# Adjacency splitting moved from two slots ahead to three, with a deeper hi/lo ring, a shifted row-sum schedule and a smaller DMA scratch

A Trainium2 kernel in raw Bass, reviewed for correctness before it was run.

## The reference

~~~python
import numpy as np
import jax
import jax.numpy as jnp
def _softmax(x, axis=-1):
    return jax.nn.softmax(x, axis=axis)
def _gelu(x):
    return jax.nn.gelu(x, approximate=True)
def _silu(x):
    return jax.nn.silu(x)
def _sigmoid(x):
    return jax.nn.sigmoid(x)
def _layernorm(x, axis=-1, eps=1e-05):
    m = jnp.mean(x, axis=axis, keepdims=True)
    v = jnp.var(x, axis=axis, keepdims=True)
    return (x - m) / jnp.sqrt(v + eps)
def _scatter_add(tgt, idx, src, axis=0):
    return tgt.at[idx].add(src)
def _segment_sum(src, seg, n):
    return jax.ops.segment_sum(src, seg, n)
kernel_name = 'mk_adj_preln_d1_adj_r2_1dba7e'
def setup_inputs(seed: int=0):
    np.random.seed(seed)
    _w = jnp.asarray
    def _rec_inputs():
        import jax
        import jax.numpy as jnp
        _gk = jax.random.key(seed)
        x = -0.0002928 + 1 * jax.random.normal(jax.random.fold_in(_gk, 1), (4096, 256), jnp.float32)
        _a = jax.random.bernoulli(jax.random.fold_in(_gk, 2), 0.000488281, (4096, 4096))
        _a = jnp.logical_or(_a, jnp.swapaxes(_a, -1, -2))
        _a = jnp.logical_or(_a, jnp.eye(4096, dtype=bool))
        _af = _a.astype(jnp.float32)
        _af = _af * jax.random.uniform(jax.random.fold_in(_gk, 3), (4096, 4096), jnp.float32, 0.05, 1)
        adj = _af
        return (x, adj)
    x, adj = _rec_inputs()
    def _L0_gnn_setup():
        import jax, jax.numpy as jnp
        import numpy as np
        N = 4096
        DIN = 256
        DOUT = 256
        key = jax.random.key(seed)
        k1, k2, k3 = jax.random.split(key, 3)
        x = jax.random.normal(k1, (N, DIN), dtype=jnp.float32)
        adj = jax.random.uniform(k2, (N, N), dtype=jnp.float32)
        W = jax.random.normal(k3, (DIN, DOUT), dtype=jnp.float32) * (1.0 / np.sqrt(DIN))
        b = jnp.zeros((DOUT,), dtype=jnp.float32)
        return {'x': x, 'adj': adj, 'W': W, 'b': b}
    _L0_gnn_all = _L0_gnn_setup()
    _L0_gnn_in = {k: v for k, v in _L0_gnn_all.items() if k in ('W', 'b')}
    del _L0_gnn_all
    return {'x': x, 'adj': adj, 'L0_gnn_W': _L0_gnn_in['W'], 'L0_gnn_b': _L0_gnn_in['b']}
def reference(x, adj, L0_gnn_W, L0_gnn_b):
    import jax
    import jax.numpy as jnp
    def _L0_gnn_ref(x, adj, W, b):
        import jax, jax.numpy as jnp
        import numpy as np
        N = 4096
        DIN = 256
        DOUT = 256
        rowsum = adj.sum(axis=1)
        d_inv_sqrt = jnp.where(rowsum > 0, rowsum ** (-0.5), 0.0)
        normalized_adj = d_inv_sqrt[:, None] * adj * d_inv_sqrt[None, :]
        support = normalized_adj @ x
        out = support @ W + b
        return jax.nn.relu(out)
    h = jnp.maximum(_layernorm(x, axis=-1), 0.0)
    x = x + _L0_gnn_ref(h, adj, L0_gnn_W, L0_gnn_b)
    return x
_drawn_inputs = setup_inputs
def setup_inputs(seed=0):
    import zlib
    import numpy as np
    out = dict(_drawn_inputs(seed))
    spreads = {'L0_gnn_b': (0.0, 0.1)}
    factors = {}
    for name, (base, spread) in spreads.items():
        noise = np.random.default_rng([zlib.crc32(name.encode()), seed]).standard_normal(out[name].shape)
        drawn = base * np.exp(spread * noise) if base else spread * noise
        out[name] = jnp.asarray(drawn.astype(out[name].dtype))
    for name, factor in factors.items():
        out[name] = (out[name] * factor).astype(out[name].dtype)
    return out
~~~

## The kernel before

This version passed the check below.

~~~python
from contextlib import ExitStack
import numpy as np
import concourse.bass as bass
from concourse import mybir
ALU = mybir.AluOpType
ACT = mybir.ActivationFunctionType
F32 = mybir.dt.float32
F32R = mybir.dt.float32r
P = 128
DMA = 16
EPS = 1e-5
TINY = float(np.finfo(np.float32).tiny)
PW = 512
BW = PW // P
SLOT = 4
WIDTHS = [2] * 14 + [4]
NP = 8
NB = 32
STEPS = len(WIDTHS)
LAST = STEPS - 1
FIRST = [sum(WIDTHS[:k]) for k in range(STEPS)]
NARROW = [w == 2 for w in WIDTHS]
RAW = 7
AHEAD = 5
BY_VECTOR = [3, 4]
TURNED_IN = {5: 5, 6: 7, 7: 10}
LOADING = {k - 4 if c < 7 else k - 3: c for c, k in TURNED_IN.items()}
MEASURING = {k - 2: c for c, k in TURNED_IN.items()}
CENTRING = {k - 1: c for c, k in TURNED_IN.items()}
TURNING = {k: c for c, k in TURNED_IN.items()}
PROJECTING = {k + 1: c for c, k in TURNED_IN.items()}
HELD = 2
def panel_order(k):
    return list(range(HELD, NP)) + list(range(HELD)) if k == LAST else list(range(NP))
def slot_table():
    table = []
    for k, width in enumerate(WIDTHS):
        n = SLOT // width
        order = panel_order(k)
        for q in range(NP // n):
            table.append((k, q, order[q * n:(q + 1) * n]))
    return table
SLOTS = slot_table()
BASE = [next(g for g, slot in enumerate(SLOTS) if slot[0] == k) for k in range(STEPS)]
def nat_table():
    table, m = [], 2 * WIDTHS[0]
    for g in range(len(SLOTS)):
        end = min(2 * WIDTHS[0] + min(2 * (g + 1), g + 3) + max(0, g - 17) // 7, 2 * NB)
        table.append(range(m, end))
        m = end
    return table
NATS = nat_table()
def summed_in(j):
    return next((g for g in range(len(SLOTS)) if 2 * j + 1 in NATS[g]), 0)
def scale_slots():
    table = {}
    for g, (k, q, _) in enumerate(SLOTS):
        for m in NATS[g]:
            if m % 2 and m // 2 >= RAW * BW:
                last = BASE[LAST] - 1
                table.setdefault(min(g + 2, last), []).append(m // 2)
    return table
MADE = scale_slots()
def slot_done(g):
    k, q, panels = SLOTS[g]
    return NP * k + (q + 1) * len(panels) if g >= 0 else 0
def pieces(g):
    return sum(2 if NARROW[k] else 1 for k, _, _ in SLOTS[:g + 1]) if g >= 0 else 0
def at_least(eng, sem, value):
    if value > 0:
        eng.wait_ge(sem, value)
def build(nc, x, x_t, adj, adj_t, w, b, d_dram, out):
    N, D = adj.shape[0], w.shape[0]
    FD = D // P
    HALF = N // 2
    LN = 3
    LA = 4
    RING = 3
    ROT = 2
    LX = 4
    adj_rows = adj.rearrange("(p j) (c k) -> j c p k", p=P, k=HALF)
    with ExitStack() as ctx:
        def sb(name, shape, dt=F32):
            return ctx.enter_context(nc.sbuf_tensor(name, shape, dt))
        def ps(name, shape):
            return ctx.enter_context(nc.psum_tensor(name, shape, F32))
        def sem(name):
            return ctx.enter_context(nc.semaphore(name))
        w_sb = sb("w_sb", [P, FD, D])
        b_sb = sb("b_sb", [P, FD])
        ident = sb("ident", [P, P])
        minus_half = sb("minus_half", [P, BW])
        stats = sb("stats", [P, NB, 6])
        mean2 = sb("mean2", [P, BW])
        mean_dif = sb("mean_dif", [P, BW])
        mean_dif2 = sb("mean_dif2", [P, BW])
        m2 = sb("m2", [P, BW])
        m2_eps = sb("m2_eps", [P, BW])
        var = sb("var", [P, BW])
        minus_mean = sb("minus_mean", [P, NB])
        rstd = sb("rstd", [P, NB])
        part = sb("part", [P, NB, 2])
        row_sum = sb("row_sum", [P, NB])
        row_safe = sb("row_safe", [P, NB])
        row_pos = sb("row_pos", [P, NB])
        row_pow = sb("row_pow", [P, NB])
        d = sb("d", [P, NB])
        s = sb("s", [P, NB])
        G = sb("G", [P, NB, 2, D], F32R)
        acc = sb("acc", [P, NP - HELD, FD, PW])
        nat = [sb(f"nat{e}", [P, HALF]) for e in range(LN)]
        at = [sb(f"at{e}", [P, SLOT, PW]) for e in range(LA)]
        hi = [sb(f"hi{e}", [P, SLOT, PW], F32R) for e in range(RING)]
        lo = [sb(f"lo{e}", [P, SLOT, PW], F32R) for e in range(RING)]
        turned = [sb(f"turned{e}", [P, BW * D]) for e in range(2)]
        def hT(c):
            return turned[c % 2][:, :].rearrange("p (f r) -> p f r", r=PW)
        def hW(c):
            return turned[c % 2][:, :].rearrange("p (t f) -> p t f", f=D)
        def h(c):
            if c == AHEAD - 1:
                flat = acc[:, NP - HELD - 1, :, :].rearrange("p f r -> p (f r)")
            elif c < AHEAD:
                e = c % 2
                flat = at[2 + c // 2][:, 2 * e:2 * e + 2, :].rearrange("p a k -> p (a k)")
            else:
                flat = turned[c % 2][:, :]
            return flat.rearrange("p (t f) -> p t f", f=D)
        def d_row(i):
            n = HALF // PW
            return nat[i // n][:, i % n * PW:(i % n + 1) * PW]
        def x_out(pos):
            e = pos % LX
            flat = nat[2][:, e * BW * D:(e + 1) * BW * D] if e < 2 else turned[e - 2][:, :]
            return flat.rearrange("p (f r) -> p f r", r=PW)
        def total(pos):
            return acc[:, pos % (NP - HELD), :, :]
        held = [ps(f"held{e}", [P, FD, PW]) for e in range(HELD)]
        moved = [ps(f"moved{e}", [P, FD, PW]) for e in range(ROT)]
        x_landed = [sem(f"x_landed{e}") for e in range(AHEAD)]
        w_landed = sem("w_landed")
        b_landed = sem("b_landed")
        nat_landed = [sem(f"nat_landed{e}") for e in range(LN)]
        at_landed = [sem(f"at_landed{e}") for e in range(LA)]
        d_saved = sem("d_saved")
        d_row_landed = [sem(f"d_row_landed{e}") for e in range(2)]
        x_out_landed = [sem(f"x_out_landed{e}") for e in range(LX)]
        consts_made = sem("consts_made")
        x_first = sem("x_first")
        mean_first = sem("mean_first")
        stats_made = sem("stats_made")
        mean_ready = sem("mean_ready")
        rstd_ready = sem("rstd_ready")
        h_ready = sem("h_ready")
        h_turned = sem("h_turned")
        hT_ready = sem("hT_ready")
        hT_late = sem("hT_late")
        hW_done = sem("hW_done")
        hW_ready = sem("hW_ready")
        raw_hi_made = sem("raw_hi_made")
        raw_ready = sem("raw_ready")
        nat_summed = sem("nat_summed")
        s_ready = sem("s_ready")
        G_hi_made = sem("G_hi_made")
        G_ready = sem("G_ready")
        hi_ready = sem("hi_ready")
        lo_ready = sem("lo_ready")
        panel_done = sem("panel_done")
        half_done = sem("half_done")
        taken = sem("taken")
        scaled = sem("scaled")
        rectified = sem("rectified")
        out_ready = sem("out_ready")
        stored = [sem(f"stored{e}") for e in range(LX)]
        pool_step = sem("pool_step")
        uses = {}
        over = [None] * ROT
        def use(key, pair, signal, count):
            uses[key] = (pair, over[pair])
            over[pair] = (signal, count)
        def turned_signal(c):
            if c in BY_VECTOR:
                return hT_late, BY_VECTOR.index(c) + 1
            return hT_ready, c + 1 - sum(b < c for b in BY_VECTOR)
        for c in range(AHEAD):
            use(("turn", c), c % ROT, *turned_signal(c))
        use(("project", AHEAD - 1), AHEAD % ROT, raw_ready, AHEAD)
        gathered = 0
        for k in range(STEPS):
            for pos, i in enumerate(panel_order(k)):
                if i >= HELD:
                    use(("panel", k, i), gathered % ROT, taken, gathered + 1)
                    gathered += 1
                if pos == 0 and k in TURNING:
                    use(("turn", TURNING[k]), gathered % ROT, *turned_signal(TURNING[k]))
                if pos == 0 and k in PROJECTING:
                    c = PROJECTING[k]
                    signal, count = (raw_ready, c + 1) if c < RAW else (hW_ready, c - RAW + 1)
                    use(("project", c), gathered % ROT, signal, count)
        def pair_of(key):
            return moved[uses[key][0]]
        def chunk_product(c):
            return held[c % 2] if c < AHEAD - 1 else pair_of(("project", c))
        def G_count(j):
            return j - RAW * BW + 1
        block = ctx.enter_context(nc.Block())
        @block.sync
        def _(sp):
            def load_x(c):
                if c >= AHEAD:
                    sp.wait_ge(hW_done, c - 1)
                sp.dma_start(h(c), x[c]).then_inc(x_landed[c % AHEAD], DMA)
            def save_d():
                sp.wait_ge(s_ready, NB)
                sp.dma_start(d_dram, d[:, :]).then_inc(d_saved, DMA)
            def spread_d():
                sp.wait_ge(d_saved, DMA)
                row = d_dram.rearrange("p j -> (p j)").rearrange("(o r) -> o r", o=1)
                for e in range(2):
                    half = row[:, e * HALF:(e + 1) * HALF]
                    sp.dma_start(nat[e][:, :], half.to_broadcast([P, HALF])).then_inc(d_row_landed[e], DMA)
            def load_nat(m):
                at_least(sp, nat_summed, m - LN + 1)
                sp.dma_start(nat[m % LN][:, :], adj_rows[m // 2, m % 2]).then_inc(nat_landed[m % LN], DMA)
            def load_slot(g):
                if g in (2, 3):
                    sp.wait_ge(h_turned, 2 * (g - 1))
                at_least(sp, lo_ready, pieces(g - LA))
                sp.dma_start(at[g % LA][:, :, :], adj_t[g]).then_inc(at_landed[g % LA], DMA)
            half = BW // 2
            sp.dma_start(h(0)[:, 0:half, :], x[0][:, 0:half, :]).then_inc(x_first, DMA)
            sp.dma_start(h(0)[:, half:BW, :], x[0][:, half:BW, :]).then_inc(x_landed[0], DMA)
            load_x(1)
            sp.dma_start(w_sb[:, :, :], w.rearrange("(f p) n -> p f n", p=P)).then_inc(w_landed, DMA)
            load_x(2)
            load_x(3)
            for m in range(2 * WIDTHS[0]):
                load_nat(m)
                if m == 1:
                    load_x(4)
            load_slot(0)
            load_slot(1)
            load_slot(2)
            sp.dma_start(b_sb[:, :], b).then_inc(b_landed, DMA)
            order = panel_order(LAST)
            for g, (k, q, _) in enumerate(SLOTS):
                if k == LAST and q == 1:
                    sp.wait_ge(nat_summed, 2 * NB)
                    sp.wait_ge(G_ready, G_count(NB - 1))
                    for pos in range(LX):
                        sp.dma_start(x_out(pos), x_t[order[pos]]).then_inc(x_out_landed[pos], DMA)
                if g == BASE[LAST]:
                    spread_d()
                if q == 0 and k in LOADING:
                    load_x(LOADING[k])
                for m in NATS[g]:
                    load_nat(m)
                if g + 3 < len(SLOTS):
                    load_slot(g + 3)
                if g == BASE[LAST] - 1:
                    save_d()
            for pos in range(NP - 1):
                sp.wait_ge(out_ready, pos + 1)
                sp.dma_start(out[order[pos]], x_out(pos)).then_inc(stored[pos % LX], DMA)
                if pos + LX < NP:
                    sp.wait_ge(stored[pos % LX], DMA * (pos // LX + 1))
                    sp.dma_start(x_out(pos), x_t[order[pos + LX]]).then_inc(x_out_landed[pos % LX], DMA)
            for f in range(FD):
                sp.wait_ge(out_ready, NP + f)
                sp.dma_start(out[order[NP - 1], :, f, :],
                             x_out(NP - 1)[:, f, :]).then_inc(stored[(NP - 1) % LX], DMA)
            for e in range(LX):
                pieces_stored = len(range(e, NP, LX)) + (FD - 1 if e == (NP - 1) % LX else 0)
                sp.wait_ge(stored[e], DMA * pieces_stored)
        @block.scalar
        def _(act):
            def sum_nat(m):
                act.wait_ge(nat_landed[m % LN], DMA * (m // LN + 1))
                nc.scalar.activation(nat[m % LN][:, :], nat[m % LN][:, :], ACT.Copy,
                                     accum_out=part[:, m // 2, m % 2:m % 2 + 1]).then_inc(nat_summed, 1)
            def round_slot(g):
                k = SLOTS[g][0]
                act.wait_ge(at_landed[g % LA], DMA * (g // LA + 1))
                at_least(act, panel_done, slot_done(g - RING))
                if not NARROW[k]:
                    nc.scalar.copy(hi[g % RING][:, :, :], at[g % LA][:, :, :]).then_inc(hi_ready, 1)
                    return
                for c in range(2):
                    j = FIRST[k] + c
                    act.wait_ge(s_ready, j + 1)
                    nc.scalar.activation(hi[g % RING][:, 2 * c:2 * c + 2, :], at[g % LA][:, 2 * c:2 * c + 2, :],
                                         ACT.Copy, scale=s[:, j:j + 1]).then_inc(hi_ready, 1)
            def take_turned(c):
                act.wait_ge(h_turned, c + 1)
                if 2 <= c < AHEAD:
                    act.wait_ge(hW_done, c - 1)
                nc.scalar.copy(hT(c), pair_of(("turn", c))[:, :, :]).then_inc(hT_ready, 1)
            def round_raw(c):
                act.wait_ge(hW_done, c + 1)
                nc.scalar.copy(G[:, BW * c:BW * (c + 1), 0, :],
                               chunk_product(c)[:, :, :].rearrange("p a (t f) -> p (a t) f", f=D)
                               ).then_inc(raw_hi_made, 1)
            def take_product(c):
                act.wait_ge(hW_done, c + 1)
                nc.scalar.copy(hW(c), chunk_product(c)[:, :, :].rearrange("p a (t f) -> p (a t) f", f=D)
                               ).then_inc(hW_ready, 1)
            def rectify(pos, f):
                act.wait_ge(scaled, FD * pos + f + 1)
                nc.scalar.activation(total(pos)[:, f, :], total(pos)[:, f, :], ACT.Relu,
                                     bias=b_sb[:, f:f + 1]).then_inc(rectified, 1)
            take_turned(0)
            sum_nat(0)
            take_turned(1)
            round_raw(0)
            take_turned(2)
            sum_nat(1)
            sum_nat(2)
            round_raw(1)
            sum_nat(3)
            round_raw(2)
            round_slot(0)
            round_raw(3)
            round_slot(1)
            round_raw(4)
            for g, (k, q, _) in enumerate(SLOTS):
                ahead = g + 2 < len(SLOTS) and SLOTS[g + 2][1] != 0
                if ahead:
                    round_slot(g + 2)
                for m in NATS[g]:
                    sum_nat(m)
                if not ahead and g + 2 < len(SLOTS):
                    round_slot(g + 2)
                if q == 0 and k in TURNING:
                    take_turned(TURNING[k])
                if q == 0 and k in PROJECTING:
                    if PROJECTING[k] < RAW:
                        round_raw(PROJECTING[k])
                    else:
                        take_product(PROJECTING[k])
                if k == LAST:
                    if q == 0:
                        act.wait_ge(b_landed, DMA)
                    else:
                        for f in range(FD):
                            rectify(q - 1, f)
            for f in range(FD):
                rectify(NP - 1, f)
        @block.gpsimd
        def _(pool):
            step = [0]
            def then(ins):
                step[0] += 1
                ins.then_inc(pool_step, 1)
                pool.wait_ge(pool_step, step[0])
            then(nc.gpsimd.memset(minus_half[:, :], -0.5))
            then(nc.gpsimd.memset(ident[:, :], 0.0))
            nc.gpsimd.affine_select(out=ident[:, :], in_=ident[:, :], compare_op=ALU.not_equal, fill=1.0,
                                    base=0, pattern=[[-1, P]], channel_multiplier=1).then_inc(consts_made, 1)
            def mean_of(c, first=0):
                tiles = slice(c * BW + first, (c + 1) * BW)
                pool.wait_ge(stats_made, BW * (c + 1))
                then(nc.gpsimd.tensor_tensor(out=mean2[:, first:BW], in0=stats[:, tiles, 1], in1=stats[:, tiles, 4],
                                             op=ALU.add))
                nc.gpsimd.tensor_scalar(minus_mean[:, tiles], mean2[:, first:BW], -0.5, None,
                                        ALU.mult).then_inc(mean_ready, 1)
                pool.wait_ge(mean_ready, c + 1)
            def mean_of_first():
                pool.wait_ge(stats_made, BW // 2)
                then(nc.gpsimd.tensor_tensor(out=mean2[:, 0:BW // 2], in0=stats[:, 0:BW // 2, 1],
                                             in1=stats[:, 0:BW // 2, 4], op=ALU.add))
                nc.gpsimd.tensor_scalar(minus_mean[:, 0:BW // 2], mean2[:, 0:BW // 2], -0.5, None,
                                        ALU.mult).then_inc(mean_first, 1)
            def rstd_of(c):
                tiles = slice(c * BW, (c + 1) * BW)
                then(nc.gpsimd.tensor_tensor(out=mean_dif[:, :], in0=stats[:, tiles, 1], in1=stats[:, tiles, 4],
                                             op=ALU.subtract))
                then(nc.gpsimd.tensor_tensor(out=m2[:, :], in0=stats[:, tiles, 2], in1=stats[:, tiles, 5],
                                             op=ALU.add))
                then(nc.gpsimd.tensor_tensor(out=mean_dif2[:, :], in0=mean_dif[:, :], in1=mean_dif[:, :],
                                             op=ALU.mult))
                then(nc.gpsimd.tensor_scalar(m2_eps[:, :], m2[:, :], 1.0 / D, EPS, ALU.mult, ALU.add))
                then(nc.gpsimd.tensor_scalar(mean_dif2[:, :], mean_dif2[:, :], 0.25, None, ALU.mult))
                then(nc.gpsimd.tensor_tensor(out=var[:, :], in0=mean_dif2[:, :], in1=m2_eps[:, :], op=ALU.add))
                nc.gpsimd.tensor_tensor(out=rstd[:, tiles], in0=var[:, :], in1=minus_half[:, :],
                                        op=ALU.pow).then_inc(rstd_ready, 1)
            def scale_of(j):
                one = slice(j, j + 1)
                pool.wait_ge(nat_summed, 2 * (j + 1))
                then(nc.gpsimd.tensor_tensor(out=row_sum[:, one], in0=part[:, j, 0:1], in1=part[:, j, 1:2],
                                             op=ALU.add))
                nc.gpsimd.tensor_scalar(row_pos[:, one], row_sum[:, one], 0.0, None, ALU.is_gt)
                then(nc.gpsimd.tensor_scalar(row_safe[:, one], row_sum[:, one], TINY, None, ALU.max))
                then(nc.gpsimd.tensor_tensor(out=row_pow[:, one], in0=row_safe[:, one], in1=minus_half[:, 0:1],
                                             op=ALU.pow))
                then(nc.gpsimd.tensor_tensor(out=d[:, one], in0=row_pow[:, one], in1=row_pos[:, one], op=ALU.mult))
                pool.wait_ge(rstd_ready, j // BW + 1)
                nc.gpsimd.tensor_tensor(out=s[:, one], in0=d[:, one], in1=rstd[:, one],
                                        op=ALU.mult).then_inc(s_ready, 1)
            mean_of_first()
            mean_of(0, BW // 2)
            mean_of(1)
            mean_of(2)
            rstd_of(0)
            mean_of(3)
            mean_of(4)
            scale_of(0)
            rstd_of(1)
            scale_of(1)
            for j in range(WIDTHS[0], NB):
                k = SLOTS[summed_in(j) - 1][0]
                if k in MEASURING and SLOTS[summed_in(j - 1) - 1][0] < k:
                    mean_of(MEASURING[k])
                    rstd_of(MEASURING[k])
                scale_of(j)
                if j in (3, 5, 7):
                    rstd_of((j + 1) // 2)
        @block.vector
        def _(dve):
            def take_stats(c):
                for t in range(BW):
                    if c == 0 and t == 0:
                        dve.wait_ge(x_first, DMA)
                    if t == (BW // 2 if c == 0 else 0):
                        dve.wait_ge(x_landed[c % AHEAD], DMA * (c // AHEAD + 1))
                    nc.vector.bn_stats(stats[:, c * BW + t, :], h(c)[:, t, :]).then_inc(stats_made, 1)
            def centre(c):
                for t in range(BW):
                    j = BW * c + t
                    if c == 0 and t == 0:
                        dve.wait_ge(mean_first, 1)
                    if t == (BW // 2 if c == 0 else 0):
                        dve.wait_ge(mean_ready, c + 1)
                    nc.vector.tensor_scalar(h(c)[:, t, :], h(c)[:, t, :], minus_mean[:, j:j + 1], 0.0,
                                            ALU.add, ALU.max).then_inc(h_ready, 1)
            def take_turned(c):
                dve.wait_ge(h_turned, c + 1)
                dve.wait_ge(hW_done, c - 1)
                nc.vector.tensor_copy(hT(c), pair_of(("turn", c))[:, :, :]).then_inc(hT_late, 1)
            def rest_of_raw(c):
                dve.wait_ge(raw_hi_made, c + 1)
                tiles = slice(BW * c, BW * (c + 1))
                nc.vector.tensor_tensor(out=G[:, tiles, 1, :],
                                        in0=chunk_product(c)[:, :, :].rearrange("p a (t f) -> p (a t) f", f=D),
                                        in1=G[:, tiles, 0, :].bitcast(F32), op=ALU.subtract).then_inc(raw_ready, 1)
            def make_G(j):
                c = j // BW
                own = hW(c)[:, j % BW, :]
                dve.wait_ge(hW_ready, c - RAW + 1)
                dve.wait_ge(s_ready, j + 1)
                nc.vector.tensor_scalar(G[:, j, 0, :], own, s[:, j:j + 1], None, ALU.mult).then_inc(G_hi_made, 1)
                dve.wait_ge(G_hi_made, G_count(j))
                nc.vector.scalar_tensor_tensor(out=G[:, j, 1, :], in0=own, scalar=s[:, j:j + 1],
                                               in1=G[:, j, 0, :].bitcast(F32), op0=ALU.mult,
                                               op1=ALU.subtract).then_inc(G_ready, 1)
            def subtract(g, c=0):
                k = SLOTS[g][0]
                dve.wait_ge(hi_ready, pieces(g - 1) + c + 1)
                at_least(dve, panel_done, slot_done(g - RING))
                if NARROW[k]:
                    j = FIRST[k] + c
                    tiles = slice(2 * c, 2 * c + 2)
                    nc.vector.scalar_tensor_tensor(out=lo[g % RING][:, tiles, :], in0=at[g % LA][:, tiles, :],
                                                   scalar=s[:, j:j + 1], in1=hi[g % RING][:, tiles, :].bitcast(F32),
                                                   op0=ALU.mult, op1=ALU.subtract).then_inc(lo_ready, 1)
                else:
                    nc.vector.tensor_tensor(out=lo[g % RING][:, :, :], in0=at[g % LA][:, :, :],
                                            in1=hi[g % RING][:, :, :].bitcast(F32),
                                            op=ALU.subtract).then_inc(lo_ready, 1)
            def gather(k, pos):
                i = panel_order(k)[pos]
                if i < HELD:
                    return
                dve.wait_ge(panel_done, NP * k + pos + 1)
                own = acc[:, i - HELD, :, :]
                pair = pair_of(("panel", k, i))
                if k == 0:
                    nc.vector.tensor_copy(own, pair[:, :, :]).then_inc(taken, 1)
                else:
                    dve.wait_ge(taken, (NP - HELD) * (k - 1) + i - HELD + 1)
                    nc.vector.tensor_tensor(out=own, in0=pair[:, :, :], in1=own, op=ALU.add).then_inc(taken, 1)
            def scale_rows(pos):
                i = panel_order(LAST)[pos]
                dve.wait_ge(d_row_landed[i * PW // HALF], DMA)
                if i < HELD:
                    dve.wait_ge(out_ready, pos - (NP - HELD) + 1)
                    if pos < NP - 1:
                        dve.wait_ge(panel_done, NP * LAST + pos + 1)
                else:
                    dve.wait_ge(taken, (NP - HELD) * LAST + i - HELD + 1)
                for f in range(FD):
                    if pos == NP - 1:
                        dve.wait_ge(half_done, f + 1)
                    whole = held[i][:, f, :] if i < HELD else total(pos)[:, f, :]
                    nc.vector.tensor_tensor(out=total(pos)[:, f, :], in0=whole, in1=d_row(i),
                                            op=ALU.mult).then_inc(scaled, 1)
            def add_x(pos):
                dve.wait_ge(rectified, FD * (pos + 1))
                dve.wait_ge(x_out_landed[pos % LX], DMA * (pos // LX + 1))
                nc.vector.tensor_tensor(out=x_out(pos), in0=total(pos), in1=x_out(pos),
                                        op=ALU.add).then_inc(out_ready, 1)
            def add_last_x(f):
                pos = NP - 1
                dve.wait_ge(rectified, FD * pos + f + 1)
                dve.wait_ge(x_out_landed[pos % LX], DMA * (pos // LX + 1))
                nc.vector.tensor_tensor(out=x_out(pos)[:, f, :], in0=total(pos)[:, f, :], in1=x_out(pos)[:, f, :],
                                        op=ALU.add).then_inc(out_ready, 1)
            take_stats(0)
            centre(0)
            take_stats(1)
            centre(1)
            take_stats(2)
            centre(2)
            take_stats(3)
            centre(3)
            rest_of_raw(0)
            take_stats(4)
            centre(4)
            take_turned(3)
            rest_of_raw(1)
            take_turned(4)
            rest_of_raw(2)
            for g in range(2):
                for c in range(2):
                    subtract(g, c)
                rest_of_raw(3 + g)
            for g, (k, q, panels) in enumerate(SLOTS):
                if NARROW[k] and NARROW[SLOTS[g + 2][0]]:
                    for p in range(2):
                        gather(k, 2 * q + p)
                        subtract(g + 2, p)
                elif NARROW[k]:
                    for p in range(2):
                        gather(k, 2 * q + p)
                    subtract(g + 2)
                elif g + 2 < len(SLOTS):
                    subtract(g + 2)
                if q == 0 and k in PROJECTING and PROJECTING[k] < RAW:
                    rest_of_raw(PROJECTING[k])
                if q == 0 and k in MEASURING:
                    take_stats(MEASURING[k])
                if q == 0 and k in CENTRING:
                    centre(CENTRING[k])
                for j in MADE.get(g, ()):
                    make_G(j)
                if k == LAST:
                    if q >= 1:
                        add_x(q - 1)
                    gather(k, q)
                    scale_rows(q)
            for f in range(FD):
                add_last_x(f)
        @block.tensor
        def _(pe):
            def pair_free(key):
                if uses[key][1] is not None:
                    signal, count = uses[key][1]
                    pe.wait_ge(signal, count)
            def turn(c):
                key = ("turn", c)
                pair_free(key)
                for t in range(BW):
                    pe.wait_ge(h_ready, BW * c + t + 1)
                    for f in range(FD):
                        mm = nc.tensor.transpose(pair_of(key)[:, f, t * P:(t + 1) * P],
                                                 h(c)[:, t, f * P:(f + 1) * P], ident[:, :])
                mm.then_inc(h_turned, 1)
            def project(c):
                half = BW // 2
                if c >= AHEAD - 1:
                    pair_free(("project", c))
                elif c >= 2:
                    pe.wait_ge(raw_ready, c - 1)
                signal, count = turned_signal(c)
                pe.wait_ge(signal, count)
                for a in range(2):
                    for t in range(half):
                        tile = half * a + t
                        for f in range(FD):
                            mm = nc.tensor.matmul(chunk_product(c)[:, a, t * D:(t + 1) * D],
                                                  hT(c)[:, f, tile * P:(tile + 1) * P], w_sb[:, f, :],
                                                  start=(f == 0), stop=(f == FD - 1))
                mm.then_inc(hW_done, 1)
            def multiply(k, pos, i, g, p):
                if i < HELD:
                    into = held[i]
                    if k == 0:
                        pe.wait_ge(raw_ready, AHEAD - HELD + i)
                else:
                    into = pair_of(("panel", k, i))
                    pair_free(("panel", k, i))
                n = len(SLOTS[g][2])
                outer = [(c, f) for f in range(FD) for c in range(WIDTHS[k])] if (k, pos) == (LAST, NP - 1) else \
                    [(c, f) for c in range(WIDTHS[k]) for f in range(FD)]
                for c, f in outer:
                    j = FIRST[k] + c
                    t = c * n + p
                    if f == 0 and (c == 0 or NARROW[k]):
                        pe.wait_ge(hi_ready, pieces(g - 1) + c + 1)
                        pe.wait_ge(lo_ready, pieces(g - 1) + c + 1)
                    if f == 0 and pos == 0:
                        if j < RAW * BW:
                            pe.wait_ge(raw_ready, j // BW + 1)
                        else:
                            pe.wait_ge(G_ready, G_count(j))
                    begins = c == 0 and (i >= HELD or k == 0)
                    ends = c == WIDTHS[k] - 1 and (i >= HELD or k == LAST)
                    big, small = (G[:, j, a, f * P:(f + 1) * P] for a in range(2))
                    nc.tensor.matmul(into[:, f, :], big, hi[g % RING][:, t, :], start=begins, stop=False)
                    nc.tensor.matmul(into[:, f, :], big, lo[g % RING][:, t, :], start=False, stop=False)
                    mm = nc.tensor.matmul(into[:, f, :], small, hi[g % RING][:, t, :], start=False, stop=ends)
                    if (k, pos) == (LAST, NP - 1) and c == WIDTHS[k] - 1:
                        mm.then_inc(half_done, 1)
                    if pos < HELD and c == 0 and f == FD - 1:
                        amid(k, pos)
                if (k, pos) != (LAST, NP - 1):
                    mm.then_inc(panel_done, 1)
            def amid(k, pos):
                if pos == 0 and k in TURNING:
                    turn(TURNING[k])
                if pos == 0 and k in PROJECTING:
                    project(PROJECTING[k])
            pe.wait_ge(consts_made, 1)
            turn(0)
            pe.wait_ge(w_landed, DMA)
            project(0)
            turn(1)
            turn(2)
            project(1)
            turn(3)
            project(2)
            turn(4)
            project(3)
            project(4)
            for g, (k, q, panels) in enumerate(SLOTS):
                for p, i in enumerate(panels):
                    pos = q * len(panels) + p
                    multiply(k, pos, i, g, p)
def kernel(**inputs):
    import concourse.bacc as bacc
    from concourse.bass_utils import run_bass_kernel_spmd
    x, adj, w, b = (np.asarray(inputs[name]) for name in ("x", "adj", "L0_gnn_W", "L0_gnn_b"))
    n, dim = x.shape
    blocks = adj.reshape(NP, PW, P, NB)
    slots = [blocks[panels, :, :, FIRST[k]:FIRST[k] + WIDTHS[k]].transpose(2, 3, 0, 1).reshape(P, SLOT, PW)
             for k, _, panels in SLOTS]
    arrays = {
        "in_x": np.ascontiguousarray(x.reshape(P, NP, BW, dim).transpose(1, 0, 2, 3)),
        "in_x_t": np.ascontiguousarray(x.reshape(NP, PW, dim // P, P).transpose(0, 3, 2, 1)),
        "in_adj": np.ascontiguousarray(adj),
        "in_adj_t": np.ascontiguousarray(np.stack(slots)),
        "in_w": np.ascontiguousarray(w),
        "in_b": np.ascontiguousarray(b.reshape(dim // P, P).T),
    }
    nc = bacc.Bacc("TRN2", target_bir_lowering=False, num_devices=1)
    args = [nc.dram_tensor(name, a.shape, mybir.dt.from_np(a.dtype), kind="ExternalInput").ap()
            for name, a in arrays.items()]
    d_dram = nc.dram_tensor("d_dram", (P, NB), F32).ap()
    out = nc.dram_tensor("out", arrays["in_x_t"].shape, F32, kind="ExternalOutput").ap()
    build(nc, *args, d_dram, out)
    r = run_bass_kernel_spmd(nc, [arrays], core_ids=[0])
    return np.ascontiguousarray(np.asarray(r.results[0]["out"]).transpose(0, 3, 2, 1)).reshape(n, dim)
~~~

## The change

The adjacency slots are split into a rounded `hi` part on ScalarE and a remainder `lo` on VectorE before TensorE multiplies them. From the second step on, the split runs three slots ahead of the matmuls instead of two, so that TensorE waits less when the other two engines are busy with row sums, turned chunks or products. The `hi`/`lo` ring grows from three to four buffers to hold the extra slot, and the row sums start one half-row earlier so that the scales are ready in time. The software DMA scratch is cut to 1024 bytes to pay for the two added buffers.

~~~diff
--- before.py
+++ after.py
@@ -44,15 +44,19 @@
 BASE = [next(g for g, slot in enumerate(SLOTS) if slot[0] == k) for k in range(STEPS)]
 def nat_table():
     table, m = [], 2 * WIDTHS[0]
     for g in range(len(SLOTS)):
-        end = min(2 * WIDTHS[0] + min(2 * (g + 1), g + 3) + max(0, g - 17) // 7, 2 * NB)
+        end = min(2 * WIDTHS[0] + min(2 * (g + 1), g + 3) + (g > BASE[1]) + max(0, g - 17) // 7, 2 * NB)
         table.append(range(m, end))
         m = end
     return table
 NATS = nat_table()
 def summed_in(j):
     return next((g for g in range(len(SLOTS)) if 2 * j + 1 in NATS[g]), 0)
+def split_in(g):
+    if g < BASE[1]:
+        return [g + 2]
+    return [s for s in ([g + 2, g + 3] if g == BASE[1] else [g + 3]) if s < len(SLOTS)]
 def scale_slots():
     table = {}
     for g, (k, q, _) in enumerate(SLOTS):
         for m in NATS[g]:
@@ -74,9 +78,9 @@
     FD = D // P
     HALF = N // 2
     LN = 3
     LA = 4
-    RING = 3
+    RING = 4
     ROT = 2
     LX = 4
     adj_rows = adj.rearrange("(p j) (c k) -> j c p k", p=P, k=HALF)
     with ExitStack() as ctx:
@@ -322,15 +326,16 @@
             round_raw(3)
             round_slot(1)
             round_raw(4)
             for g, (k, q, _) in enumerate(SLOTS):
-                ahead = g + 2 < len(SLOTS) and SLOTS[g + 2][1] != 0
-                if ahead:
-                    round_slot(g + 2)
+                for slot in split_in(g):
+                    if SLOTS[slot][1] != 0:
+                        round_slot(slot)
                 for m in NATS[g]:
                     sum_nat(m)
-                if not ahead and g + 2 < len(SLOTS):
-                    round_slot(g + 2)
+                for slot in split_in(g):
+                    if SLOTS[slot][1] == 0:
+                        round_slot(slot)
                 if q == 0 and k in TURNING:
                     take_turned(TURNING[k])
                 if q == 0 and k in PROJECTING:
                     if PROJECTING[k] < RAW:
@@ -523,18 +528,15 @@
                 for c in range(2):
                     subtract(g, c)
                 rest_of_raw(3 + g)
             for g, (k, q, panels) in enumerate(SLOTS):
-                if NARROW[k] and NARROW[SLOTS[g + 2][0]]:
-                    for p in range(2):
+                tiles = [(slot, c) for slot in split_in(g) for c in range(2 if NARROW[SLOTS[slot][0]] else 1)]
+                for p in range(2):
+                    if NARROW[k]:
                         gather(k, 2 * q + p)
-                        subtract(g + 2, p)
-                elif NARROW[k]:
-                    for p in range(2):
-                        gather(k, 2 * q + p)
-                    subtract(g + 2)
-                elif g + 2 < len(SLOTS):
-                    subtract(g + 2)
+                    half = len(tiles) // 2
+                    for slot, c in (tiles[half:] if p else tiles[:half]):
+                        subtract(slot, c)
                 if q == 0 and k in PROJECTING and PROJECTING[k] < RAW:
                     rest_of_raw(PROJECTING[k])
                 if q == 0 and k in MEASURING:
                     take_stats(MEASURING[k])
@@ -650,9 +652,9 @@
         "in_adj_t": np.ascontiguousarray(np.stack(slots)),
         "in_w": np.ascontiguousarray(w),
         "in_b": np.ascontiguousarray(b.reshape(dim // P, P).T),
     }
-    nc = bacc.Bacc("TRN2", target_bir_lowering=False, num_devices=1)
+    nc = bacc.Bacc("TRN2", target_bir_lowering=False, num_devices=1, dynamic_dma_scratch_size=1024)
     args = [nc.dram_tensor(name, a.shape, mybir.dt.from_np(a.dtype), kind="ExternalInput").ap()
             for name, a in arrays.items()]
     d_dram = nc.dram_tensor("d_dram", (P, NB), F32).ap()
     out = nc.dram_tensor("out", arrays["in_x_t"].shape, F32, kind="ExternalOutput").ap()
~~~

## The check

The check is the build for the chip, then a run in the instruction-level simulator with its race detector on. The run must end, and the outputs must be finite and agree with the reference within bounds. The ways it can end:

A. it passes
B. a data race: two accesses to the same memory (SBUF, PSUM or DRAM) that nothing orders, a PSUM bank conflict among them
C. a semaphore race: a wait that different increments can meet, or an increment or clear that is not ordered with a wait and can change what the wait sees
D. deadlock or hang: instructions wait on each other for ever, whether the build finds the cycle, the simulator stops, or the run times out
E. NaN or inf turns up in an output or on the way
F. wrong values: finite, but they differ from the reference by more than the check allows
G. a read of memory that was never written or still holds another tile's data, or an access out of bounds
H. the build refuses the kernel: no space, an operand or instruction that the hardware rules do not allow, or a check of the builder such as low-precision accumulation
I. the chip stops the program with an error

## The review, before the run

There are 64 slots: 14 narrow steps of four, then eight wide slots from 56. `BASE[1]` is 4.

**SBUF space.** This is the place that deserves the least trust. Per partition:
- G takes 65536 bytes; `acc` and `nat` take 24576 each.
- `at`, `hi` and `lo` take 32768 each; `turned` takes 8192.
- The small tensors take about 4728.

The sum is 225912 bytes. The Trainium skill (SBUF — State Buffer) gives 224 KiB, or 229376, less the descriptor scratch. With `dynamic_dma_scratch_size=1024`, 228352 remain, so about 2.4 KB is spare, against about 3.4 KB before. Padding of the eight smallest tensors fits in that. Every DMA is issued by `sp.dma_start`. The Trainium skill (DMA: Bandwidth & Descriptors) ties the SBUF descriptor ring to GpSimd-issued DMAs only, so nothing here uses the scratch. The remaining doubt is whether the builder accepts the value.

**Order of splits.** `split_in` gives slots 2 to 5 for g = 0..3, [6, 7] at g = 4, then g+3 up to 63 at g = 60, then nothing. Each slot appears once and in order. ScalarE's two passes by `q` keep that order, because 6 and 7 both have q ≠ 0. The `pieces(...)` counts on `hi_ready` and `lo_ready` therefore still match on VectorE and TensorE.

**Ring reuse.** `round_slot` and `subtract` wait `slot_done(g - RING)`. At iteration g, slot g+3 waits for slot g-1 to be multiplied, the same distance as before. `panel_done` also covers VectorE's old read of `hi`, since TensorE waited on that slot's `lo_ready`. Slot 3 now starts without a wait, in a fresh buffer.

**The `at` ring.** LA stays 4. `load_slot(g+3)` waits for `lo` of slot g-1, which VectorE makes in iteration g-4 once the lead is three. No cycle follows.

**Sync queue against ScalarE.** ScalarE's iteration g now needs the load that sync issues in its own iteration g, after `load_nat` for `NATS[g]`. With r entries there, the last waits for a sum already made only if r ≤ 3. The table has r ≤ 2 (g = 0, 1, 5, 24, 31, 38, 45).

- `load_x(7)` at slot 28 waits for `project(5)` in slot 24, and slots through 30 are already loaded.
- `save_d` comes after `load_slot(58)` and needs 64 sums; the last is made at g = 52.
- The g = 57 wait for G needs `make_G(31)`, which is in `MADE[54]`.

**Scales in time.** For k ≥ 2, slot 4k is rounded in iteration 4k-3 after that iteration's sums. It needs 4k+4 sums. The table has at least 4k+5 for k ≥ 2, and 9 against 8 for k = 1. At k = 2 that is 13 against 12.

**GpSimd triggers.** The shifted table moves `summed_in`. `mean_of(5)`, `(6)` and `(7)` now fire once each, at j = 10, 14 and 21. They wait for statistics from VectorE iterations 12, 20 and 32, which need scales only through j = 7, 11 and 17. `centre` in iterations 16, 24 and 36 follows. `rstd` for j = 20, 24 and 28 is made before use.

**VectorE loop.** Narrow slots interleave one gather with one tile. g = 4 does two tiles per gather, both gathers being held panels. A single wide tile falls in the second half, after both gathers, as before. Gathers free the `moved` pairs, and each split between two gathers depends only on earlier TensorE slots.

**Tail.** At g = 57, `round_slot(60)` and `subtract(60)` wait for `panel_done` 113, which is slot 56. `rectify(0)` follows `scale_rows(0)` from iteration 56. Slots 61 to 63 split nothing.

**G for j ≥ 28.** `MADE` is 48, 50, 52 and 54, after `take_product(7)` at 44.

**Safe and untouched.** PSUM pairs, start flags, `nat` and `turned` reuse for outputs, layouts, dtypes and arithmetic are unchanged. All four `hi`/`lo` buffers are written before they are read.

Chances: A 88%, B 2%, C 0.5%, D 2%, E 0.5%, F 0.5%, G 1%, H 5%, I 0.5%.

Forecast: A

## The result

The version passed the check. It also gave the right result on a Trainium2 chip.

## An earlier try

An earlier version of this change failed with a data race:

~~~text
RaceCondition: Single-core race (core 0)
WRITE(at2) without proper synchronization with prior op READ(at2) which is DVE instruction #68, but this WRITE is only synchronized with DVE instructions through #67. The current op is SDMA packets on HWDGE queue of SP (qSPDynamicHW) engines 0,1,2,3,4,5,6,7,8,9,10,11,12,13,14,15 (#34 on engine 0).
Prior Instruction I-1565 : DVE TensorScalarPtr wait:S[panel_done]>=6 out=[dt.float32r@lo2_set+1024:[[2048, 128], [1, 1024]]] in=[dt.float32@at2_set+1024:[[2048, 128], [1, 1024]], dt.float32@s_set+3:[[32, 128], [1, 1]], dt.float32@hi2_set+1024:[[2048, 128], [1, 1024]]] op0=AluOpType.mult reverse0=False op1=AluOpType.subtract reverse1=False apply_transpose=False is_tensor_scalar_addr=False is_scalar_tensor_tensor=True is_tensor_tensor_scan=False negate_second_output=False  update:S[lo_ready]++1
Current Instruction I-108 :  SP DMACopy wait:S[lo_ready]>=14 out=[dt.float32@at2_set:[[2048, 128], [1, 2048]]] in=[dt.float32@in_adj_t_set+2621440:[[2048, 128], [1, 2048]]] queue=qSPDynamicHW mode=Copy oob_is_err=True cce_op=AluOpType.bypass single_packet=False ant_dge_precooked=True  update:S[at_landed2]+=16
~~~

From that version to this one:

~~~diff
--- before.py
+++ after.py
@@ -529,14 +529,13 @@
                     subtract(g, c)
                 rest_of_raw(3 + g)
             for g, (k, q, panels) in enumerate(SLOTS):
+                tiles = [(slot, c) for slot in split_in(g) for c in range(2 if NARROW[SLOTS[slot][0]] else 1)]
                 for p in range(2):
                     if NARROW[k]:
                         gather(k, 2 * q + p)
-                    for slot in split_in(g):
-                        if NARROW[SLOTS[slot][0]]:
-                            subtract(slot, p)
-                        elif p == 1:
-                            subtract(slot)
+                    half = len(tiles) // 2
+                    for slot, c in (tiles[half:] if p else tiles[:half]):
+                        subtract(slot, c)
                 if q == 0 and k in PROJECTING and PROJECTING[k] < RAW:
                     rest_of_raw(PROJECTING[k])
                 if q == 0 and k in MEASURING:
~~~

## Which parts matter

Each of these was run through the same check:

- the change without its part at lines 48 to 48 (from `end = min(2 * WIDTHS[0] + min(2 * (g + 1), g + 3) + max(0, g - 17) // `) of the kernel before: passed the check
- the change without its part at lines 78 to 78 (from `RING = 3`) of the kernel before: passed the check

## Why

**Order of `lo_ready`.** This is the place the earlier try decides. VectorE raises `lo_ready`, and sync and TensorE treat it as a running count in slot order: `load_slot(g)` waits `pieces(g - LA)`, and `multiply` waits `pieces(g - 1) + c + 1`. At g = 4, `split_in` returns `[6, 7]`, the only iteration that splits two slots.

The earlier code ran `subtract(slot, p)` inside a loop over both slots for each p. Its order was 6.0, 7.0, 6.1, 7.1. Slots 0 to 5 give 12 increments, so 6.0 made 13, 7.0 made 14 and 6.1 made 15.

The load of slot 10 into `at2` waits `pieces(6)` = 14. That value arrived while 6.1 still had `at2` to read. The message agrees:
- The write waits `S[lo_ready]>=14`, and its source offset 2621440 is 10 × 262144.
- The read is of `at2_set+1024`, scaled by `s_set+3` (j = 3), and waits `panel_done` 6, which is `slot_done(2)`. That is slot 6, second half.

By the same count, TensorE's wait for 6.1 is also 14. The message reports only `at2`.

This version builds `tiles` as 6.0, 6.1, 7.0, 7.1 and gives two to each p. Count 14 now means that slot 6 is finished. A wide slot is one entry; `len(tiles) // 2` is 0, so it falls after the second gather.

**`hi_ready`.** ScalarE rounds 6 and 7 whole, one after the other, because both have q ≠ 0. The `pieces(g - 1) + c + 1` waits therefore hold there as well.

**Ring reuse.** The waits are written as `slot_done(g - RING)`, so they follow the depth. With four buffers, slot g+3 waits for slot g-1. With three, it waits for slot g itself, and that run passed. The fourth buffer is thus not needed for order; what it gains in time is not shown.

**Scales.** Slot 4k is rounded in iteration 4k-3 for k ≥ 2 and, up to k = 13, needs 4k+4 row sums. The old table has exactly 4k+4 by the end of that iteration's sums until its later extra terms begin. The new one has at least one more. The run without line 48 passed, so the shift is slack and not a condition.

What makes equality enough is that slots with q = 0 are rounded after `sum_nat(m)`. Suppose `round_slot(8)` were moved ahead of the sums at g = 5. It would stand first on ScalarE and wait for `s_ready` 6, which needs 12 sums. Only 11 precede it, and the twelfth would stand behind it on the same engine. That would hang (not run).

**Space.** The tensors total 225912 bytes per partition, and 1024 of scratch leaves room within 229376. With the usual 16 KiB scratch the four-deep ring would not fit by that arithmetic (not run). No DMA here is issued from GpSimd.

**Not settled.** The scratch size and `split_in` were not left out separately. The GpSimd schedule for chunks 5 to 7 is covered only by whole runs passing.

## On a chip

The result states that this version also gave the right values on a Trainium2 chip, which covers the smaller DMA scratch and float32r numerics for that run. One right run does not cover every timing: the Trainium skill (PSUM — Partial Sum Buffer) says the hardware does not arbitrate or stall colliding accesses, so safety at other engine speeds rests on the semaphore waits in the code. No speed figure is shown.

## The review in hindsight

The forecast was right. The deciding steps were the slot order from `split_in`, the ring waits and the count of sums against scales; the two part-left-out runs agree that neither the ring depth nor the shifted table holds up correctness.

One step was thin. After arguing slot order from `split_in` and ScalarE's two passes, the review wrote "The `pieces(...)` counts on `hi_ready` and `lo_ready` therefore still match on VectorE and TensorE." But `lo_ready` is raised by VectorE, and its order comes from the `tiles` list and its cut at `half`. Later the review says only "g = 4 does two tiles per gather", without listing 6.0, 6.1, 7.0, 7.1 as values 13 to 16. Each slot being split once and in slot order on ScalarE would also be true of the earlier try, which raced. The conclusion holds, but the line that closes it was not quoted.

The review put its least trust in SBUF space. The earlier try shows that VectorE's order at g = 4 was the more fragile place.

## What to carry to other kernels

Where one semaphore counts pieces of work by position, a wait for n shows that given pieces are done only if the producer is bound to finish them among its first n. When the lead of a software pipeline changes, find the transition trip that does two units at once and write out each increment's value in the producer engine's own order. Check the consumers that reuse buffers on that count, the DMA reload above all. A matching total does not show that a given value means the right piece is done.
